# A change to a kernel

A Trainium2 kernel in Tile for eight cores. Each change is traced through the code before it is run; then its result is given, and at the end why.

## The inputs

From the reference program:

~~~python
kernel_name = 'mk_xattn_ffn_d1_seqx_r4_ef2cb3'
~~~

The reference program's inputs, by name, type and shape, before any split over the cores:

~~~text
x: bfloat16 [16, 256, 512]
fside_S2_0: bfloat16 [256]
ctx_2048: bfloat16 [16, 256, 512]
L0_xattn_k: bfloat16 [32, 512]
L0_ffn_gate_w: bfloat16 [64, 512]
L0_ffn_gate_up_proj: bfloat16 [64, 512, 384]
L0_ffn_down_proj: bfloat16 [64, 192, 512]
L0_ffn_shared_gate_w: bfloat16 [384, 512]
L0_ffn_shared_up_w: bfloat16 [384, 512]
L0_ffn_shared_down_w: bfloat16 [512, 384]
~~~

## The kernel

This version passes the check below. Parts that the changes do not touch are left out, as marked.

~~~python
import concourse.bass as bass
from concourse import mybir
from concourse.libnrt import PhysicalAddress, get_dma_mask_from_physical, logical_to_physical_core_id
from concourse.masks import make_identity
F16 = mybir.dt.float16
BF = mybir.dt.bfloat16
F32 = mybir.dt.float32
I32 = mybir.dt.int32
U32 = mybir.dt.uint32
ALU = mybir.AluOpType
ACT = mybir.ActivationFunctionType
AX = mybir.AxisListType
MESH = ("core_a", "core_b", "hbm")
NB, NH, NI, L, P = 16, 4, 8, 512, 128
NL = 11
NE = NB - NL
PL, PE_ = 8 * NL, 16 * NE
CAP = 56
W = 520
EPS = 1e-5
def input_shard_spec():
    return {
        "x": (None, MESH, None),
        "ctx_2048": (None, MESH, None),
        "fside_S2_0": (MESH,),
        "L0_xattn_k": (MESH, None),
        "L0_ffn_gate_up_proj": (MESH, None, None),
        "L0_ffn_down_proj": (MESH, None, None),
    }
def kernel(tc, ins, outs):
# ... lines 31 to 37 left out
    kp = nc.dram_tensor("kpad", [NH, 640], BF)
    agd = nc.dram_tensor("agd", [8, NH, P, L], F16)
    snd = nc.dram_tensor("snd", [2048 + 1024, W], BF)
    x2d = nc.dram_tensor("x2d", [NH * P, L], BF)
    dense = nc.dram_tensor("dense", [4096 + 1024, L], BF)
    from contextlib import ExitStack
    def rev(ap):
        return ap[:, ::-1]
    with ExitStack() as es:
# ... lines 47 to 51 left out
        def pst(shape, dt, tag, bufs):
            return ps.tile(shape, dt, name=tag, tag=tag, bufs=bufs)
        zk = cst.tile([NH, 128], BF, name="zk")
        nc.vector.memset(zk[:], 0.0)
        wz = cst.tile([P, L], F16, name="wz")
        nc.vector.memset(wz[:], 0.0)
        x_sb = cst.tile([P, NH, L], BF, name="x_sb", tag="rc0")
        c_sb = cst.tile([P, NH, L], BF, name="c_sb", tag="rc1")
        T = cst.tile([P, NH, L], BF, name="T", tag="rc2")
        kap = kp[:, :]
        skb = cst.tile([P, 32], BF, name="skb")
        gw = yp.tile([64, L], BF, name="gw")
        sgw = yp.tile([P, 3, L], BF, name="sgw")
        suw = yp.tile([P, 3, L], BF, name="suw")
        sdw = cst.tile([P, 4, 384], BF, name="sdw")
        wgu = [cst.tile([P, 2, 4, 2, 192], BF, name="wgu%d" % q, tag="big%d" % q) for q in range(4)]
        sls = [cst.tile([P, 2, P], F16, name="sl%d" % q) for q in range(2)]
        wdn = cst.tile([P, 8, 2, L], BF, name="wdn")
        zt = yp.tile([P, 4, W], BF, name="zt")
        def load_xc(h):
            nc.sync.dma_start(out=x_sb[:, h, :], in_=x_d[:, h * NI:(h + 1) * NI, :].rearrange("b i l -> i b l"))
            nc.sync.dma_start(out=c_sb[:, h, :], in_=c_d[:, h * NI:(h + 1) * NI, :].rearrange("b i l -> i b l"))
        with tc.manual_schedule(engines={mybir.EngineType.SP, mybir.EngineType.Activation}):
            nc.scalar.dma_start(out=kp[:, 128:640], in_=k_d[:, :])
            warm = cst.tile([NH, 1], F32, name="warm")
# ... lines 77 to 93 left out
        idh = cst.tile([P, P], F16, name="idh")
        idb = cst.tile([P, P], BF, name="idb")
        E = cst.tile([P, NB], F16, name="E")
        Sel = cst.tile([P, 8 * 144], F16, name="Sel")
        Mi = cst.tile([P, NI], F32, name="Mi")
        skm = cst.tile([P, NH, NI], F32, name="skm")
        skp = cst.tile([P, NH], F32, name="skp")
        Bo = cst.tile([P, NH, P], F16, name="Bo")
        U = cst.tile([P, P], F16, name="U")
        Ui = cst.tile([P, P], F16, name="Ui")
        io_t = cst.tile([P, 32], F32, name="io_t")
        io_p = cst.tile([P, 1], F32, name="io_p")
        io_1 = cst.tile([P, P, 4], BF, name="io_1")
        th = cst.tile([P, 4], F32, name="th")
        io_e = cst.tile([P, P, 8], F16, name="io_e")
        dump = cst.tile([P, 8], F32, name="dump")
        pi = cst.tile([P, 1], I32, name="pi")
        pr = cst.tile([P, 2], I32, name="pr")
        prf = cst.tile([P, 2], F32, name="prf")
        E8 = cst.tile([P, 8], F32, name="E8")
        R8 = cst.tile([P, P], F16, name="R8")
        rs2 = cst.tile([P, 4, 8], F16, name="rs2")
        rst = cst.tile([P, 8, 32], F16, name="rst")
        RH = cst.tile([P, 8, 36], F16, name="RH")
        SH = cst.tile([P, P], F16, name="SH")
        mhalf = cst.tile([P, 1], F32, name="mhalf")
        ones = cst.tile([P, 1], F32, name="ones")
        gwT = cst.tile([P, 4, 64], BF, name="gwT")
        eb = cst.tile([P, 8, W], BF, name="eb")
        xe = cst.tile([PE_, 2, L], BF, name="xe")
        xq = cst.tile([PL, 4, L], BF, name="xq")
        fe = cst.tile([PE_, 2, L], BF, name="fe")
        falle = cst.tile([PE_, 2, 8, L], BF, name="falle")
        def keep_warm(n):
            hot = pst([P, L], F32, "sm", 1)
            for _ in range(n):
                nc.tensor.matmul(hot[:], lhsT=wz[:, 0:P], rhs=wz[:], start=True, stop=True)
        def const_0():
            nc.gpsimd.memset(mhalf[:], -0.5)
            nc.gpsimd.memset(ones[:], 1.0)
            nc.gpsimd.memset(idh[:], 0.0)
            nc.gpsimd.affine_select(out=idh[:], in_=idh[:], pattern=[[-1, P]], compare_op=ALU.not_equal, fill=1.0, base=0, channel_multiplier=1)
            nc.vector.memset(Sel[:], 0.0)
        def const_1():
            with nc.allow_low_precision(reason="0/1 entries"):
                nc.vector.tensor_reduce(out=E[:], in_=idh[:].rearrange("p (i b) -> p b i", b=NB), axis=AX.X, op=ALU.add)
            nc.vector.tensor_copy(Sel[:].rearrange("p (j x) -> p j x", x=144)[:, :, 0:NB], E[:].unsqueeze(1).to_broadcast([P, NI, NB]))
            nc.vector.tensor_copy(idb[:], idh[:])
        def const_2():
            nc.vector.tensor_reduce(out=Mi[:], in_=idh[:].rearrange("p (i b) -> p i b", b=NB), axis=AX.X, op=ALU.add)
            nc.vector.tensor_tensor(out=skm[:], in0=skb[:].rearrange("p (h i) -> p h i", i=NI), in1=Mi[:].unsqueeze(1).to_broadcast([P, NH, NI]), op=ALU.mult)
            nc.vector.tensor_reduce(out=skp[:], in_=skm[:], axis=AX.X, op=ALU.add)
        def const_Bo(h):
            nc.gpsimd.tensor_scalar(out=Bo[:, h, :].rearrange("p (j b) -> p j b", b=NB), in0=E[:].unsqueeze(1).to_broadcast([P, NI, NB]), scalar1=skp[:, h:h + 1], scalar2=None, op0=ALU.mult)
        def const_3():
            tg = pst([P, 4, 64], BF, "sm", 1)
            for f in range(4):
                nc.tensor.transpose(tg[:, f, :], gw[:, f * P:(f + 1) * P], idb[0:64, 0:64])
            nc.scalar.copy(gwT[:], tg[:])
        def const_4():
            nc.gpsimd.memset(zt[:], 0.0)
            nc.gpsimd.memset(eb[:, :, L:W], 0.0)
            for q in range(2):
                nc.sync.dma_start(out=wdn[0:64, q * 4:(q + 1) * 4, 1, :], in_=zt[0:64, :, 0:L])
            for q in range(4):
                nc.sync.dma_start(out=snd[q * 512:(q + 1) * 512, :].rearrange("(p a) f -> p a f", a=4), in_=zt[:])
        def const_5():
# ... lines 161 to 168 left out
            nc.gpsimd.iota(io_p[:], pattern=[[1, 1]], base=0, channel_multiplier=1, allow_small_or_imprecise_dtypes=True)
            nc.gpsimd.iota(th[:], pattern=[[1, 4]], base=0, channel_multiplier=0, allow_small_or_imprecise_dtypes=True)
            nc.gpsimd.iota(io_1[:], pattern=[[1, P], [0, 4]], base=1, channel_multiplier=0, allow_small_or_imprecise_dtypes=True)
            nc.gpsimd.iota(dump[:], pattern=[[128, 8]], base=2048, channel_multiplier=1, allow_small_or_imprecise_dtypes=True)
            nc.gpsimd.iota(pi[:], pattern=[[1, 1]], base=0, channel_multiplier=1)
        def const_6():
# ... lines 175 to 182 left out
            nc.vector.tensor_reduce(out=E8[:], in_=idh[:].rearrange("p (b r) -> p r b", r=8), axis=AX.X, op=ALU.add)
            nc.vector.tensor_tensor(out=R8[:].rearrange("p (b r) -> p b r", r=8), in0=U[:].rearrange("p (b r) -> p b r", r=8), in1=E8[:].unsqueeze(1).to_broadcast([P, 16, 8]), op=ALU.mult)
            nc.vector.tensor_copy(prf[:], pr[:])
            nc.vector.tensor_copy(RH[:, :, 33:35], prf[:].unsqueeze(1).to_broadcast([P, 8, 2]))
        WT_g = cst.tile([P, 4, 384], BF, name="WT_g")
        WT_u = cst.tile([P, 4, 384], BF, name="WT_u")
        WT_d = cst.tile([P, 3, L], BF, name="WT_d")
        def weight_T(blocks, tag="y", bufs=2, size=8):
            t = pst([P, size, P], BF, tag, bufs)
            q, todo = 0, []
            for src, dst, n, a in blocks:
                for f in range(n):
                    nc.tensor.transpose(t[:, q + f, :], src[:, a, f * P:(f + 1) * P], idb[:])
                todo.append((dst[:, :, a * P:(a + 1) * P], t[:, q:q + n, :], t))
                q += n
            return todo
        def weight_cp(todo):
            for dst, src, t in todo:
                nc.scalar.copy(dst, src)
        xnT = cst.tile([P, 4, NH, P], F16, name="xnT", tag="rc3")
        x2b = yp.tile([P, NH, L], BF, name="x2b")
        S = cst.tile([64, NB, NH, NI], BF, name="S")
        RT = cst.tile([P, 8, 32], BF, name="RT")
        rs_x = cst.tile([P, NH], F32, name="rs_x")
        mv_x = cst.tile([P, NH, 2], F32, name="mv_x")
        hq = cst.tile([P, 3, 4, PL], F16, name="hq")
        he = cst.tile([P, 3, 2, PE_], F16, name="he")
        vs, crs, ws, vcT, css, accs, xns, lgs, mxs, nms, exs, sms, rss, mvs, wts = ({} for _ in range(15))
        kvs, ys, yes, ycs = {}, {}, {}, {}
        def stats_x(h):
            st = wk.tile([P, 6], F32, name="stx")
            nc.vector.bn_stats(out=st[:], in_=x_sb[:, h, :])
            nc.vector.bn_aggr(out=mv_x[:, h, :], in_=st[:])
            nc.vector.tensor_scalar(out=rs_x[:, h:h + 1], in0=mv_x[:, h, 1:2], scalar1=EPS, scalar2=None, op0=ALU.add)
            nc.gpsimd.tensor_tensor(out=rs_x[:, h:h + 1], in0=rs_x[:, h:h + 1], in1=mhalf[:], op=ALU.pow)
        def prep(h):
            crs[h] = yp.tile([P, L], F16, name="cr", bufs=2)
            nc.gpsimd.tensor_copy(crs[h][:], c_sb[:, h, ::-1])
            vs[h] = yp.tile([P, L], F16, name="v", bufs=2)
            nc.vector.tensor_scalar(out=vs[h][:], in0=x_sb[:, h, ::-1], scalar1=mv_x[:, h, 0:1], scalar2=rs_x[:, h:h + 1], op0=ALU.subtract, op1=ALU.mult)
        def prep_w(h):
            ws[h] = yp.tile([P, L], F16, name="w_", bufs=2)
            nc.gpsimd.tensor_tensor(out=ws[h][:], in0=vs[h][:], in1=crs[h][:], op=ALU.mult)
        def prep_T(h):
            t = pst([P, 8, P], F16, "tp", 1)
            for m in range(4):
                nc.tensor.transpose(t[:, m, :], vs[h][:, (3 - m) * P:(4 - m) * P], idh[:])
            for m in range(4):
                nc.tensor.transpose(t[:, 4 + m, :], crs[h][:, (3 - m) * P:(4 - m) * P], idh[:])
            vcT[h] = yp.tile([P, 8, P], F16, name="vcT", bufs=2)
            nc.scalar.copy(vcT[h][:], t[:])
        def kv(s):
            h, g = divmod(s, 4)
            kvs[s] = yp.tile([P, 4, 2, P], F16, name="KV", bufs=4)
            for jj in range(2):
                j = g * 2 + jj
                va = vcT[h][:, 0:4, :].rearrange("p m (i b) -> p m i b", b=NB)
                ca = vcT[h][:, 4:8, j * 16:(j + 1) * 16].unsqueeze(2).to_broadcast([P, 4, NI, NB])
                nc.vector.tensor_tensor(out=kvs[s][:, :, jj, :].rearrange("p m (i b) -> p m i b", b=NB), in0=va, in1=ca, op=ALU.mult)
        def Y(s):
            h, g = divmod(s, 4)
            y = ys[s] = pst([P, 2, L], F32, "y", 2)
            for jj in range(2):
                for m in range(4):
                    nc.tensor.matmul(y[:, jj, m * P:], lhsT=kvs[s][:, m, jj, :], rhs=T[:, h, 0:L - m * P], start=(m == 0), stop=(m == 3), skip_group_check=True)
        def YE(s):
            yes[s] = yp.tile([P, 2, L], F16, name="ye", bufs=3)
            nc.scalar.copy(yes[s][:], ys[s][:])
        def YC(s):
            h, g = divmod(s, 4)
            ycs[s] = yp.tile([P, 2, L], F16, name="yc", bufs=3)
            nc.vector.tensor_tensor(out=ycs[s][:], in0=yes[s][:], in1=c_sb[:, h, :].unsqueeze(1).to_broadcast([P, 2, L]), op=ALU.mult)
        def SL(s):
            h, g = divmod(s, 4)
            if g == 0:
                accs[h] = pst([P, L], F32, "acc", 2)
                nc.tensor.matmul(accs[h][:], lhsT=idb[:], rhs=x_sb[:, h, :], start=True, stop=False)
            if g == 3:
                nc.tensor.matmul(accs[h][:], lhsT=idh[:], rhs=css[h][:], start=False, stop=False)
            for jj in range(2):
                j = g * 2 + jj
                nc.tensor.matmul(accs[h][:], lhsT=Sel[:, j * P:(j + 1) * P], rhs=ycs[s][:, jj, :], start=False, stop=(j == 7))
        def SP(h):
            sp_ = pst([P, L], F32, "sm", 1)
            nc.tensor.matmul(sp_[:], lhsT=Bo[:, h, :], rhs=ws[h][:], start=True, stop=True)
            lgs["sp"] = sp_
        def CS(h):
            css[h] = yp.tile([P, L], F16, name="cs", bufs=2)
            nc.vector.tensor_tensor(out=css[h][:], in0=lgs["sp"][:, ::-1], in1=c_sb[:, h, :], op=ALU.mult)
        def ln_a(h):
            st = wk.tile([P, 6], F32, name="bst")
            mvs[h] = wk.tile([P, 2], F32, name="bmv")
            rss[h] = wk.tile([P, 1], F32, name="brs")
            nc.vector.bn_stats(out=st[:], in_=accs[h][:])
            nc.vector.bn_aggr(out=mvs[h][:], in_=st[:])
            nc.vector.tensor_scalar(out=rss[h][:], in0=mvs[h][:, 1:2], scalar1=EPS, scalar2=None, op0=ALU.add)
            nc.gpsimd.tensor_tensor(out=rss[h][:], in0=rss[h][:], in1=mhalf[:], op=ALU.pow)
        n_ag = [0]
        def ln_b(h, cc):
            nb = wk.tile([P, 1], F32, name="nb")
            nc.vector.scalar_tensor_tensor(out=nb[:], in0=mvs[h][:, 0:1], scalar=-1.0, in1=rss[h][:], op0=ALU.mult, op1=ALU.mult)
            xns[h] = yp.tile([P, L], F16, name="xn", bufs=2)
            nc.scalar.activation(out=xns[h][:], in_=accs[h][:], func=ACT.Identity, bias=nb[:], scale=rss[h][:])
            n_ag[0] += cc.remote_dma_broadcast_einops(agd[:, h, :, :], xns[h][:], remote_sem=sem_ag, repeat="R p l -> S R p l")
            if h < 3:
                put_x2(h)
        def put_x2(h):
            nc.scalar.copy(x2b[:, h, :], accs[h][:])
            nc.sync.dma_start(out=x2d[h * P:(h + 1) * P, :], in_=x2b[:, h, :])
        def g_T(h):
            t3 = pst([P, 4, P], F16, "tp", 1)
            for m in range(4):
                nc.tensor.transpose(t3[:, m, :], xns[h][:, m * P:(m + 1) * P], idh[:])
            nc.scalar.copy(xnT[:, :, h, :], t3[:])
        def g_lg(h):
            lg = lgs[h] = pst([P, 64], F32, "sm", 1)
            for f in range(4):
                nc.tensor.matmul(lg[:], lhsT=xnT[:, f, h, :], rhs=gwT[:, f, :], start=(f == 0), stop=(f == 3))
            mxs[h] = wk.tile([P, 8], F32, name="mx")
            nc.vector.max(out=mxs[h][:], in_=lg[:])
            nms[h] = wk.tile([P, 1], F32, name="nm")
            nc.vector.tensor_scalar(out=nms[h][:], in0=mxs[h][:, 0:1], scalar1=-1.0, scalar2=None, op0=ALU.mult)
        def g_ex(h):
            exs[h] = wk.tile([P, 64], F32, name="ex")
            sms[h] = wk.tile([P, 1], F32, name="smx")
            nc.scalar.activation(out=exs[h][:], in_=lgs[h][:], func=ACT.Exp, bias=nms[h][:], scale=1.0, accum_out=sms[h][:])
        def g_wt(h):
            rc = wk.tile([P, 1], F32, name="rc")
            nc.vector.reciprocal(rc[:], sms[h][:])
            nc.vector.tensor_scalar(out=exs[h][:], in0=exs[h][:], scalar1=rc[:], scalar2=1e-30, op0=ALU.mult, op1=ALU.max)
            wts[h] = wk.tile([P, 64], BF, name="wt")
            nc.vector.scalar_tensor_tensor(out=wts[h][:], in0=lgs[h][:], scalar=mxs[h][:, 5:6], in1=exs[h][:], op0=ALU.is_ge, op1=ALU.mult)
        def g_S(h):
            t4 = pst([64, P], BF, "sm", 1)
            nc.tensor.transpose(t4[:], wts[h][:], idb[:])
            nc.vector.tensor_copy(S[:, :, h, :].rearrange("e b j -> e j b"), t4[:].rearrange("e (j b) -> e j b", b=NB))
        def sh_mm(dst, W, a, lo, hi):
            for f in range(4):
                nc.tensor.matmul(dst[:, lo:hi], lhsT=W[:, f, a * P:(a + 1) * P], rhs=xnT[:, f].rearrange("p h t -> p (h t)")[:, lo:hi], start=(f == 0), stop=(f == 3))
        with tc.collective(replica_groups=G8, shared_outs=[agd[:], RT[:]], sems=2) as cc:
            sem_ag, sem_rt = cc.sems
            with tc.manual_schedule(engines={mybir.EngineType.PE, mybir.EngineType.DVE, mybir.EngineType.Activation, mybir.EngineType.Pool}):
# ... lines 325 to 336 left out
                for s in range(16):
# ... lines 338 to 369 left out
                    elif g == 2:
# ... lines 371 to 380 left out
                        if h >= 2:
                            g_S(h - 2)
                    else:
                        YC(s - 1)
                        if s + 2 < 16:
# ... lines 386 to 397 left out
                g_lg(2)
                weight_cp(weight_T([(sgw, WT_g, 4, 0), (sgw, WT_g, 4, 1)]))
                SL(14)
                g_ex(2)
                SL(15)
                ln_a(3)
                todo = weight_T([(suw, WT_u, 4, 0), (suw, WT_u, 4, 1), (sgw, WT_g, 4, 2), (suw, WT_u, 4, 2)], size=16)
                weight_cp(todo[0:2])
                g_wt(2)
                ln_b(3, cc)
                g_S(2)
                gu_p = pst([P, 2, L], F32, "y", 2)
                sh_mm(gu_p[:, 0, :], WT_g, 0, 0, 384)
                g_T(3)
                sh_mm(gu_p[:, 1, :], WT_u, 0, 0, 256)
                g_lg(3)
                sh_mm(gu_p[:, 1, :], WT_u, 0, 256, 512)
                sh_mm(gu_p[:, 0, :], WT_g, 0, 384, 512)
                g_ex(3)
                weight_cp(todo[2:4])
# ... lines 418 to 421 left out
            for w in range(2):
                nc.sync.dma_start(out=xe[:, w, :], in_=x2d[:, :].rearrange("(w t b) l -> w t b l", w=2, b=NB)[w][:, NL:NB])
            for q in range(4):
                nc.sync.dma_start(out=xq[:, q, :], in_=x2d[:, :].rearrange("(m q b) l -> q m b l", q=4, b=NB)[q][:, 0:NL])
# ... lines 426 to 431 left out
        wgB = fl.tile([P, 8, 4, 2, 64], BF, name="wgB")
        M = cst.tile([P, 8, 32], F16, name="M")
        C = cst.tile([P, 8, 32], F16, name="C")
        ge = cst.tile([P, 2, P, 8], F16, name="ge")
        be = cst.tile([P, 2, 8], F16, name="be")
        RHd = cst.tile([P, 8, 36], F16, name="RHd")
        RTw = cst.tile([P, 2, 8, 32], F16, name="RTw")
        Cb = RH[:, :, 0:32]
        Gs = cst.tile([P, 8, 4], F32, name="Gs")
        cm = cst.tile([P, 8, 31], F32, name="cm")
        eq = cst.tile([P, 8, 32], F32, name="eq")
        u_ = cst.tile([P, 8], F32, name="u_")
        row = cst.tile([P, 8], F32, name="row")
        gi = cst.tile([P, 8], I32, name="gi")
        sr = cst.tile([P, 8], F32, name="sr")
        si = cst.tile([P, 8], I32, name="si")
        ww = cst.tile([P, 8], F32, name="ww")
        gx = cst.tile([P, 8, L], F16, name="gx")
        K = cst.tile([P, 8, 32], F16, name="K")
        cnt = cst.tile([P, 4, 8], F16, name="cnt")
        ci = cst.tile([P, 4, 8], F16, name="ci")
        RB = cst.tile([P, 8, 4], F16, name="RB")
        RBd = cst.tile([P, 8, 4], F16, name="RBd")
        bf_ = cst.tile([P, 8, 32], F16, name="bf_")
        D4 = cst.tile([P, 8, 4], F32, name="D4")
        uq = cst.tile([P, 8], F32, name="uq")
        bd = cst.tile([P, 8, 31], F16, name="bd")
        ui = cst.tile([P, 8], I32, name="ui")
        Bs = cst.tile([P, 8, 4], F32, name="Bs")
        g4 = cst.tile([P, 8, 4], F32, name="g4")
        hp_ = cst.tile([P, 8], F32, name="hp_")
        cv = cst.tile([P, 8], F32, name="cv")
        pos = cst.tile([P, 8], F32, name="pos")
        okv = cst.tile([P, 8], F32, name="okv")
        ov = cst.tile([P, 8], BF, name="ov")
        ovs = cst.tile([P, 8, 8], BF, name="ovs")
        ovn = cst.tile([P, 1], F32, name="ovn")
        ovi = cst.tile([1, 1], I32, name="ovi")
        giu, siu = gi[:].bitcast(U32), si[:].bitcast(U32)
        agf = agd[:].rearrange("r h p l -> (r h p) l")
        HV = (slice(0, 4), slice(4, 8))
        def early(ap):
            return ap.rearrange("p (m q b) -> p m q b", q=4, b=NB)[:, :, :, 0:NL]
        def late(ap):
            return ap.rearrange("p (t b) -> p t b", b=NB)[:, :, NL:NB]
        def by_q(ap):
            return ap.rearrange("p q (m b) -> p m q b", b=NL)
        def by_w(ap):
            return ap.rearrange("p w (t b) -> p (w t) b", b=NE)
        def sh_silu(gu_p):
            sg = wk.tile([P, 512], F16, name="sg")
            nc.scalar.activation(out=sg[:], in_=gu_p[:, 0, :], func=ACT.Silu)
            return sg
        def sh_mul(a, gu_p, sg):
            nc.vector.tensor_tensor(out=by_q(hq[:, a]), in0=early(gu_p[:, 1, :]), in1=early(sg[:]), op=ALU.mult)
            nc.vector.tensor_tensor(out=by_w(he[:, a]), in0=late(gu_p[:, 1, :]), in1=late(sg[:]), op=ALU.mult)
        with tc.manual_schedule(engines={mybir.EngineType.PE, mybir.EngineType.DVE, mybir.EngineType.Activation, mybir.EngineType.Pool}):
            for e in range(5):
                nc.gpsimd.tensor_copy(wgB[:, e], wgu[e // 2][:, e % 2, :, :, P:192])
            gu1 = pst([P, 2, L], F32, "y", 2)
            sh_mm(gu1[:, 0, :], WT_g, 1, 0, 512)
            todo = weight_T([(sdw, WT_d, 3, 0), (sdw, WT_d, 3, 1)], "tp", 1) + weight_T([(sdw, WT_d, 3, 2), (sdw, WT_d, 3, 3)], "acc", 2)
            sg0 = sh_silu(gu_p)
            weight_cp(todo)
            del todo
            nc.vector.tensor_scalar(out=M[:], in0=RT[:], scalar1=0.0, scalar2=None, op0=ALU.is_gt)
            nc.vector.tensor_tensor_scan(out=C[:].rearrange("p e t -> p (e t)"), data0=rst[:].rearrange("p e t -> p (e t)"), data1=M[:].rearrange("p e t -> p (e t)"), initial=0.0, op0=ALU.mult, op1=ALU.add)
            bp = pst([P, 2, 8], F32, "sm", 1)
            nc.tensor.matmul(bp[:, 0, :], lhsT=U[:], rhs=C[:, :, 31], start=True, stop=True)
            nc.tensor.matmul(bp[:, 1, :], lhsT=Ui[:], rhs=C[:, :, 31], start=True, stop=True)
            sh_mm(gu1[:, 1, :], WT_u, 1, 0, 512)
            nc.vector.tensor_scalar(out=be[:], in0=bp[:], scalar1=255.0, scalar2=None, op0=ALU.min)
            nc.vector.tensor_copy(RH[:, :, 32], be[:, 0, :])
            nc.vector.tensor_tensor(out=Cb, in0=C[:], in1=be[:, 0, :].unsqueeze(2).to_broadcast([P, 8, 32]), op=ALU.add)
            nc.vector.tensor_tensor(out=ge[:, 0], in0=io_e[:], in1=be[:, 0, :].unsqueeze(1).to_broadcast([P, P, 8]), op=ALU.is_ge)
            dp = pst([P, 8, 36], F32, "sm", 1)
            nc.tensor.matmul(dp[:].rearrange("p e c -> p (e c)"), lhsT=SH[:], rhs=RH[:].rearrange("p e c -> p (e c)"), start=True, stop=True)
            nc.scalar.copy(RHd[:], dp[:])
            sh_mul(0, gu_p, sg0)
            Gp = pst([P, 8, 36], F32, "acc", 2)
            for e in range(8):
                nc.tensor.matmul(Gp[:, e, :], lhsT=ge[:, 0, :, e], rhs=RHd[:, e, :], start=True, stop=True)
            gu2 = pst([P, 2, L], F32, "y", 2)
            sh_mm(gu2[:, 0, :], WT_g, 2, 0, 512)
            sh_mm(gu2[:, 1, :], WT_u, 2, 0, 512)
            sg1 = sh_silu(gu1)
            nc.scalar.copy(RTw[:, 0], RT[:])
            nc.scalar.mul(RTw[:, 1], RT[:], -1.0)
            nc.vector.tensor_scalar(out=cm[:], in0=Gp[:, :, 0:31], scalar1=io_p[:], scalar2=None, op0=ALU.is_le)
            nc.vector.tensor_reduce(out=u_[:], in_=cm[:], axis=AX.X, op=ALU.add)
            nc.vector.scalar_tensor_tensor(out=row[:], in0=u_[:], scalar=16.0, in1=Gp[:, :, 33], op0=ALU.mult, op1=ALU.add)
            nc.vector.tensor_tensor(out=gi[:], in0=row[:], in1=Gp[:, :, 34], op=ALU.add)
            nc.scalar.copy(bf_[:], Gp[:, :, 0:32])
            nc.scalar.copy(Gs[:, :, 0:3], Gp[:, :, 32:35])
            sg2 = sh_silu(gu2)
            gath = [nc.gpsimd.indirect_dma_start(out=gx[:, e, :], out_offset=None, in_=agf,
                                                 in_offset=bass.IndirectOffsetOnAxis(ap=giu[:, e:e + 1], axis=0)) for e in range(8)]
            for e in range(5, 8):
                nc.gpsimd.tensor_copy(wgB[:, e], wgu[e // 2][:, e % 2, :, :, P:192])
            nc.vector.tensor_tensor(out=ge[:, 1], in0=io_e[:], in1=be[:, 1, :].unsqueeze(1).to_broadcast([P, P, 8]), op=ALU.is_ge)
            Gt = pst([P, 8, 32], F32, "acc", 2)
            for e in range(8):
                for w in range(2):
                    nc.tensor.matmul(Gt[:, e, :], lhsT=ge[:, w, :, e], rhs=RTw[:, w, e, :], start=(w == 0), stop=(w == 1))
            sh_mul(1, gu1, sg1)
            sh_mul(2, gu2, sg2)
            nc.vector.tensor_scalar(out=Gs[:, :, 3], in0=Gp[:, :, 31], scalar1=io_p[:], scalar2=None, op0=ALU.is_gt)
            fep = pst([PE_, 2, L], F32, "y", 2)
            def base_rows(w):
                for a in range(3):
                    nc.tensor.matmul(fep[:, w, :], lhsT=he[:, a, w, :], rhs=WT_d[:, a, :], start=(a == 0), stop=False)
                nc.tensor.matmul(fep[:, w, :], lhsT=idb[0:PE_, 0:PE_], rhs=xe[:, w, :], start=False, stop=True)
            def weights():
                nc.vector.tensor_tensor(out=eq[:], in0=io_t[:].unsqueeze(1).to_broadcast([P, 8, 32]), in1=u_[:].unsqueeze(2).to_broadcast([P, 8, 32]), op=ALU.is_equal)
                nc.vector.tensor_tensor(out=eq[:], in0=Gt[:], in1=eq[:], op=ALU.mult)
            def weights_sum():
                nc.vector.tensor_reduce(out=ww[:], in_=eq[:], axis=AX.X, op=ALU.add)
                nc.vector.tensor_tensor(out=ww[:], in0=ww[:], in1=Gs[:, :, 3], op=ALU.mult)
            def bucket_1():
                nc.vector.scalar_tensor_tensor(out=K[:], in0=Cb, scalar=128.0, in1=M[:], op0=ALU.is_le, op1=ALU.mult)
                with nc.allow_low_precision(reason="counts up to 8"):
                    nc.vector.tensor_reduce(out=cnt[:].rearrange("p q e -> p e q"), in_=K[:].rearrange("p e (m q) -> p e q m", q=4), axis=AX.X, op=ALU.add)
                nc.vector.tensor_tensor_scan(out=ci[:].rearrange("p q e -> p (q e)"), data0=rs2[:].rearrange("p q e -> p (q e)"), data1=cnt[:].rearrange("p q e -> p (q e)"), initial=0.0, op0=ALU.mult, op1=ALU.add)
            bk = pst([P, 3, 32], F32, "acc", 2)
            rp, db, Bp = bk[:, 0, 0:NH], bk[:, 1, :], bk[:, 2, :].rearrange("p (e q) -> p e q", q=NH)
            def bucket_2():
                nc.tensor.matmul(rp, lhsT=R8[:], rhs=ci[:, :, 7], start=True, stop=True)
                nc.vector.tensor_tensor(out=ci[:], in0=ci[:], in1=cnt[:], op=ALU.subtract)
                nc.vector.tensor_tensor(out=RB[:], in0=ci[:].rearrange("p q e -> p e q"), in1=rp.unsqueeze(1).to_broadcast([P, 8, NH]), op=ALU.add)
            def bucket_2b():
                nc.tensor.matmul(db, lhsT=SH[:], rhs=RB[:].rearrange("p e q -> p (e q)"), start=True, stop=True)
                nc.scalar.copy(RBd[:].rearrange("p e q -> p (e q)"), db)
            def bucket_3():
                nc.vector.tensor_tensor(out=bd[:], in0=bf_[:, :, 1:32], in1=bf_[:, :, 0:31], op=ALU.subtract)
                nc.vector.tensor_tensor(out=bf_[:, :, 0], in0=bf_[:, :, 0], in1=Gs[:, :, 0], op=ALU.subtract)
                nc.vector.tensor_copy(ui[:], u_[:])
                nc.vector.tensor_copy(bf_[:, :, 1:32], bd[:])
            def bucket_3b():
                for e in range(8):
                    nc.tensor.matmul(Bp[:, e, :], lhsT=ge[:, 0, :, e], rhs=RBd[:, e, :], start=True, stop=True)
                nc.vector.tensor_scalar(out=ui[:], in0=ui[:], scalar1=3, scalar2=None, op0=ALU.bitwise_and)
                nc.vector.tensor_tensor(out=row[:], in0=row[:], in1=Gs[:, :, 2], op=ALU.add)
                nc.vector.tensor_tensor(out=bf_[:, :, 0:31], in0=bf_[:, :, 0:31], in1=cm[:], op=ALU.mult)
                nc.vector.tensor_copy(uq[:], ui[:])
                nc.vector.memset(bf_[:, :, 31:32], 0.0)
            def bucket_4():
                nc.vector.tensor_reduce(out=D4[:], in_=bf_[:].rearrange("p e (m q) -> p e q m", q=4), axis=AX.X, op=ALU.add)
                nc.vector.tensor_tensor(out=g4[:], in0=uq[:].unsqueeze(2).to_broadcast([P, 8, NH]), in1=th[:].unsqueeze(1).to_broadcast([P, 8, NH]), op=ALU.is_equal)
                nc.vector.tensor_tensor(out=cv[:], in0=u_[:], in1=uq[:], op=ALU.subtract)
                nc.vector.tensor_tensor(out=D4[:], in0=Bp, in1=D4[:], op=ALU.add)
                nc.vector.scalar_tensor_tensor(out=cv[:], in0=cv[:], scalar=NL / 4.0, in1=Gs[:, :, 2], op0=ALU.mult, op1=ALU.add)
            def bucket_5():
                nc.vector.tensor_tensor(out=Bs[:], in0=D4[:], in1=g4[:], op=ALU.mult)
                nc.vector.tensor_scalar(out=eb[:, :, L], in0=cv[:], scalar1=1.0, scalar2=None, op0=ALU.add)
                nc.vector.tensor_reduce(out=pos[:], in_=Bs[:], axis=AX.X, op=ALU.add)
                nc.vector.scalar_tensor_tensor(out=hp_[:], in0=Gs[:, :, 2], scalar=NL - 0.5, in1=Gs[:, :, 3], op0=ALU.is_le, op1=ALU.mult)
            def bucket_6():
                nc.vector.scalar_tensor_tensor(out=sr[:], in0=Gs[:, :, 1], scalar=CAP / 512.0, in1=pos[:], op0=ALU.mult, op1=ALU.add)
                nc.vector.scalar_tensor_tensor(out=okv[:], in0=pos[:], scalar=CAP - 0.5, in1=hp_[:], op0=ALU.is_le, op1=ALU.mult)
                nc.vector.scalar_tensor_tensor(out=sr[:], in0=uq[:], scalar=8.0 * CAP, in1=sr[:], op0=ALU.mult, op1=ALU.add)
                nc.vector.tensor_tensor(out=ov[:], in0=Gs[:, :, 3], in1=okv[:], op=ALU.subtract)
                nc.vector.tensor_tensor(out=sr[:], in0=sr[:], in1=dump[:], op=ALU.subtract)
                nc.vector.tensor_tensor(out=sr[:], in0=sr[:], in1=okv[:], op=ALU.mult)
                nc.vector.tensor_tensor(out=si[:], in0=sr[:], in1=dump[:], op=ALU.add)
            gxTs, gus, hds, scat = {}, {}, {}, []
            def x_T(e):
                t = pst([P, 4, P], F16, "sm" if e % 2 else "tp", 1)
                for f in range(4):
                    nc.tensor.transpose(t[:, f, :], gx[:, e, :].rearrange("s (p a) -> s a p", a=4)[:, f, :], idh[:])
                gxTs[e] = wk.tile([P, 4, P], F16, name="gxT")
                nc.vector.tensor_copy(gxTs[e][:], t[:])
            def x_gu(e):
                gy = pst([P, 2, L], F32, "y", 2)
                gu = gy[:, 0, 0:384].rearrange("p (a t) -> p a t", a=3)
                for a in range(3):
                    for f in range(4):
                        w = wgu[e // 2][:, e % 2, f, a, 0:P] if a < 2 else wgB[:, e, f].rearrange("p k c -> p (k c)")
                        nc.tensor.matmul(gu[:, a, :], lhsT=w, rhs=gxTs[e][:, f, :], start=(f == 0), stop=(f == 3))
                sl = sls[e % 2]
                nc.scalar.activation(out=sl[:, 0, :], in_=gu[:, 0, :], func=ACT.Silu)
                nc.scalar.activation(out=sl[64:P, 1, :], in_=gu[0:64, 2, :], func=ACT.Silu)
                gus[e] = gu
            def x_hd(e):
                hds[e] = wk.tile([P, 2, P], F16, name="hd")
                nc.vector.tensor_tensor(out=hds[e][:], in0=gus[e][:, 1:3, :], in1=sls[e % 2][:], op=ALU.mult)
            def x_dn(e):
                eo = pst([P, L], F32, "acc", 2)
                nc.tensor.matmul(eo[:], lhsT=hds[e][:, 0, :], rhs=wdn[:, e, 0, :], start=True, stop=False)
                nc.tensor.matmul(eo[:], lhsT=hds[e][:, 1, :], rhs=wdn[:, e, 1, :], start=False, stop=True)
                nc.scalar.activation(out=eb[:, e, 0:L], in_=eo[:], func=ACT.Copy, scale=ww[:, e:e + 1])
            def x_sc(e):
                d = nc.gpsimd.indirect_dma_start(out=snd[:, :], out_offset=bass.IndirectOffsetOnAxis(ap=siu[:, e:e + 1], axis=0),
                                                 in_=eb[:, e, :], in_offset=None)
                for p in scat:
                    tc.declare_no_dep(d.ins, p.ins, reason="the rows of two experts' slots differ")
                scat.append(d)
            base_rows(0)
            bucket_1()
            x_T(0)
            weights()
            base_rows(1)
            for w in range(2):
                nc.scalar.copy(fe[:, w, :], fep[:, w, :])
            bucket_2()
            weights_sum()
        falls = [fl.tile([PL, 8, L], BF, name="fall%d" % q) for q in range(4)]
        rcv = [cst.tile([2 * CAP, 4, W], BF, name="rcv%d" % q, tag="rc%d" % q) for q in range(4)]
        fin = cst.tile([P, NH, L], BF, name="fin")
        def put_late(w):
            return nc.sync.dma_start(out=out[:, :, :].rearrange("b (r w t) l -> w t b r l", w=2, t=16)[w][:, NL:NB], in_=falle[:, w])
        with tc.collective(replica_groups=G8, shared_outs=[r[:] for r in rcv] + [ovs[:], falle[:]] + [f[:] for f in falls], sems=10) as cc:
            with tc.manual_schedule(engines={mybir.EngineType.PE, mybir.EngineType.DVE, mybir.EngineType.Activation, mybir.EngineType.Pool, mybir.EngineType.SP}):
                for e in range(8):
                    if e == 0:
                        x_gu(0)
                        x_T(1)
                        bucket_2b()
                        x_hd(0)
                        n1 = cc.remote_dma_broadcast_einops(falle[:], fe[:], remote_sem=cc.sems[4], repeat="R p w l -> S p w R l")
                        for p in gath:
                            tc.add_manual_dep(cc.last_trigger.ins, p.ins.name, mybir.DependencyInfo(mybir.DependencyClass.Sync, mybir.DependencyReason.DATA), reason="the queues are the gathers' first")
                        cc.wait_inc(cc.sems[4], n1, acquire=[falle[:]])
                    else:
                        if e + 1 < 8:
                            x_T(e + 1)
# ... lines 657 to 682 left out
                def send(q):
                    return cc.remote_dma_broadcast_einops(rcv[q][:], snd[q * 8 * CAP:(q + 1) * 8 * CAP, :], remote_sem=cc.sems[q], rearrange="R (S a k) n -> S (k R) a n", sizes={"a": 4})
                def exchange(q):
                    n1 = send(q)
                    for p in scat:
                        tc.add_manual_dep(cc.last_trigger.ins, p.ins.name, mybir.DependencyInfo(mybir.DependencyClass.Sync, mybir.DependencyReason.DATA), reason="every expert's rows")
                    cc.wait_inc(cc.sems[q], n1, acquire=[rcv[q][:]])
                def combine(q):
                    cl = wk.tile([2 * CAP, 4], BF, name="cl")
                    nc.vector.tensor_copy(cl[:], rcv[q][:, :, L])
                    oh = wk.tile([2 * CAP, PL, 4], BF, name="oh")
                    nc.vector.tensor_tensor(out=oh[:], in0=io_1[0:2 * CAP, 0:PL], in1=cl[:].unsqueeze(1).to_broadcast([2 * CAP, PL, 4]), op=ALU.is_equal)
                    for a in range(4):
                        nc.tensor.matmul(os_[q][:], lhsT=oh[:, :, a], rhs=rcv[q][:, a, 0:L], start=False, stop=(a == 3))
                    nc.scalar.copy(fin[0:PL, q, :], os_[q][:])
                def own(q):
                    return nc.vector.tensor_copy(falls[q][:, 0], fin[0:PL, q])
# ... lines 700 to 702 left out
                for q in range(4):
                    o = pst([PL, L], F32, "acc" if q < 2 else "y", 2)
                    os_.append(o)
                    for a in range(3):
                        nc.tensor.matmul(o[:], lhsT=hq[:, a, q, :], rhs=WT_d[:, a, :], start=(a == 0), stop=False)
                    nc.tensor.matmul(o[:], lhsT=idb[0:PL, 0:PL], rhs=xq[:, q, :], start=False, stop=False)
                keep_warm(8)
                combine(0)
# ... lines 711 to 714 left out
            def collect(qs, first=False):
                for arm in tc.SwitchCoreId([mybir.EngineType.Pool, mybir.EngineType.SP], n=512):
# ... lines 717 to 720 left out
                    for q in qs:
                        if first and q == 1:
                            n1 = send(3)
                        if rank == 0:
                            if first and q == 0:
                                d = put_late(1)
                                tc.add_manual_dep(d.ins, own0.ins.name, mybir.DependencyInfo(mybir.DependencyClass.Sync, mybir.DependencyReason.DATA), reason="not before the exchange")
                            cc.wait_inc(cc.sems[6 + q], total, acquire=[falls[q][:]])
                            nc.sync.dma_start(out=out[:, :, :].rearrange("b (r m q) l -> q m b r l", m=8, q=4)[q][:, 0:NL], in_=falls[q][:])
                        else:
                            cc.remote_dma(falls[q][:, rank], fin[0:PL, q], remote_sem=cc.sems[6 + q], pid=pa.pnc, routing_id=pa.rid,
                                          dma_engine_mask=get_dma_mask_from_physical(arm.pa.phys, phys[0]))
                if first:
                    cc.wait_inc(cc.sems[3], n1, acquire=[rcv[3][:]])
            collect([0, 1], True)
            with tc.manual_schedule(engines={mybir.EngineType.PE, mybir.EngineType.DVE, mybir.EngineType.Activation, mybir.EngineType.Pool, mybir.EngineType.SP}):
                combine(3)
                own(2)
                own(3)
                nc.vector.tensor_reduce(out=ovn[:], in_=ovs[:].rearrange("p r e -> p (r e)"), axis=AX.X, op=ALU.add)
                on_ = pst([1, 1], F32, "sm", 1)
                nc.tensor.matmul(on_[:], lhsT=ovn[:], rhs=ones[:], start=True, stop=True)
                nc.vector.tensor_copy(ovi[:], on_[:])
            collect([2, 3])
        full = nc.values_load(ovi[:], min_val=0, max_val=65536)
        with tc.If(full > 0):
            fs, fi = cst.tile([P, 8], F32, name="fs"), cst.tile([P, 8], I32, name="fi")
            rout = cst.tile([P, NH, L], BF, name="rout", tag="gx")
            x2r = cst.tile([P, NH, L], BF, name="x2r", tag="rc0")
            zr = cst.tile([P, 4, L], BF, name="zr", tag="rc1")
            fallf = [cst.tile([P, 8, L], BF, name="fallf%d" % h, tag="big%d" % h) for h in range(NH)]
# ... lines 752 to 756 left out
            nc.vector.tensor_tensor(out=fs[:], in0=row[:], in1=dump[:], op=ALU.subtract)
            nc.vector.tensor_tensor(out=fs[:], in0=fs[:], in1=Gs[:, :, 3], op=ALU.mult)
            nc.vector.tensor_tensor(out=fi[:], in0=fs[:], in1=dump[:], op=ALU.add)
            fiu = fi[:].bitcast(U32)
# ... lines 761 to 766 left out
            hid = cst.tile([P, 3, NH * P], F16, name="hid", tag="rc3")
            for a in range(3):
                nc.vector.tensor_copy(early(hid[:, a, :]), by_q(hq[:, a]))
                nc.vector.tensor_copy(late(hid[:, a, :]), by_w(he[:, a]))
            for h in range(NH):
                o = pst([P, L], F32, "acc", 2)
                for a in range(3):
                    nc.tensor.matmul(o[:], lhsT=hid[:, a, h * P:(h + 1) * P], rhs=WT_d[:, a, :], start=(a == 0), stop=False)
                nc.tensor.matmul(o[:], lhsT=idb[:], rhs=x2r[:, h, :], start=False, stop=True)
                nc.vector.tensor_tensor(out=fin[:, h, :], in0=o[:], in1=rout[:, h, :], op=ALU.add)
            with tc.collective(replica_groups=G8, shared_outs=[f[:] for f in fallf], sems=1) as cc:
# ... lines 778 to 782 left out
~~~

## The check

Each version is built for the chip and then run in the instruction-level simulator with its race detector on. The run must end, and the outputs must be finite and agree with the reference within bounds. A version can fail by a data race, a semaphore race, a deadlock, NaN or inf, wrong values, a read of memory that it has not written, or a refusal by the build. The simulator fills memory that was never written with NaN and refuses most reads of bytes that still belong to an earlier tile. Tile gives a tile its slot at its first write; tiles of one tag take their slots in the order in which the code first writes them, while other ready work may be reordered; a deadlock over slots is found when the kernel is built. The race detector takes semaphore waits and drains, with what follows from them, as order. Queue order serves between TensorE's matmuls and transposes, except in the row-tile case below; on another engine it does not order a compute instruction's write after an earlier compute instruction's read, whatever the distance. It also counts as data races, when nothing orders them, two engines on one PSUM bank and 32-partition quadrant, reads included; two matmuls from different row tiles of one tiling mode into one bank and quadrant; and two Pool instructions in which different Q7 cores both read or both write the same 16 partitions, the cores being counted from each operand's start partition. A wait on an engine's compute instruction covers its earlier compute instructions. Most reads of SBUF or PSUM bytes last written under another tensor's name are refused, padding included.

## Change 1, to the kernel above

~~~diff
--- before.py
+++ after.py
@@ -480,18 +480,18 @@
             return ap.rearrange("p w (t b) -> p (w t) b", b=NE)
         def sh_silu(gu_p):
             sg = wk.tile([P, 512], F16, name="sg")
-            nc.scalar.activation(out=sg[:], in_=gu_p[:, 0, :], func=ACT.Silu)
+            nc.scalar.activation(out=sg[:], in_=gu_p, func=ACT.Silu)
             return sg
         def sh_mul(a, gu_p, sg):
-            nc.vector.tensor_tensor(out=by_q(hq[:, a]), in0=early(gu_p[:, 1, :]), in1=early(sg[:]), op=ALU.mult)
-            nc.vector.tensor_tensor(out=by_w(he[:, a]), in0=late(gu_p[:, 1, :]), in1=late(sg[:]), op=ALU.mult)
+            nc.vector.tensor_tensor(out=by_q(hq[:, a]), in0=early(gu_p), in1=early(sg[:]), op=ALU.mult)
+            nc.vector.tensor_tensor(out=by_w(he[:, a]), in0=late(gu_p), in1=late(sg[:]), op=ALU.mult)
         with tc.manual_schedule(engines={mybir.EngineType.PE, mybir.EngineType.DVE, mybir.EngineType.Activation, mybir.EngineType.Pool}):
-            for e in range(5):
+            for e in range(2):
                 nc.gpsimd.tensor_copy(wgB[:, e], wgu[e // 2][:, e % 2, :, :, P:192])
             gu1 = pst([P, 2, L], F32, "y", 2)
             sh_mm(gu1[:, 0, :], WT_g, 1, 0, 512)
             todo = weight_T([(sdw, WT_d, 3, 0), (sdw, WT_d, 3, 1)], "tp", 1) + weight_T([(sdw, WT_d, 3, 2), (sdw, WT_d, 3, 3)], "acc", 2)
-            sg0 = sh_silu(gu_p)
+            sg0 = sh_silu(gu_p[:, 0, :])
             weight_cp(todo)
             del todo
             nc.vector.tensor_scalar(out=M[:], in0=RT[:], scalar1=0.0, scalar2=None, op0=ALU.is_gt)
@@ -507,43 +507,49 @@
             dp = pst([P, 8, 36], F32, "sm", 1)
             nc.tensor.matmul(dp[:].rearrange("p e c -> p (e c)"), lhsT=SH[:], rhs=RH[:].rearrange("p e c -> p (e c)"), start=True, stop=True)
             nc.scalar.copy(RHd[:], dp[:])
-            sh_mul(0, gu_p, sg0)
+            sh_mul(0, gu_p[:, 1, :], sg0)
+            nc.gpsimd.tensor_tensor(out=ge[:, 1], in0=io_e[:], in1=be[:, 1, :].unsqueeze(1).to_broadcast([P, P, 8]), op=ALU.is_ge)
+            gu2g, gu2u = pst([P, 512], F32, "tp", 1), pst([P, 512], F32, "acc", 2)
+            def gu2_mm(dst, W, f):
+                nc.tensor.matmul(dst[:], lhsT=W[:, f, 2 * P:3 * P], rhs=xnT[:, f].rearrange("p h t -> p (h t)"), start=(f == 0), stop=(f == 3))
+            gu2_mm(gu2g, WT_g, 0)
+            gu2_mm(gu2g, WT_g, 1)
             Gp = pst([P, 8, 36], F32, "acc", 2)
             for e in range(8):
                 nc.tensor.matmul(Gp[:, e, :], lhsT=ge[:, 0, :, e], rhs=RHd[:, e, :], start=True, stop=True)
-            gu2 = pst([P, 2, L], F32, "y", 2)
-            sh_mm(gu2[:, 0, :], WT_g, 2, 0, 512)
-            sh_mm(gu2[:, 1, :], WT_u, 2, 0, 512)
-            sg1 = sh_silu(gu1)
+            gu2_mm(gu2g, WT_g, 2)
+            gu2_mm(gu2g, WT_g, 3)
+            for f in range(4):
+                gu2_mm(gu2u, WT_u, f)
+            sg1 = sh_silu(gu1[:, 0, :])
             nc.scalar.copy(RTw[:, 0], RT[:])
             nc.scalar.mul(RTw[:, 1], RT[:], -1.0)
+            sg2 = sh_silu(gu2g[:])
             nc.vector.tensor_scalar(out=cm[:], in0=Gp[:, :, 0:31], scalar1=io_p[:], scalar2=None, op0=ALU.is_le)
             nc.vector.tensor_reduce(out=u_[:], in_=cm[:], axis=AX.X, op=ALU.add)
             nc.vector.scalar_tensor_tensor(out=row[:], in0=u_[:], scalar=16.0, in1=Gp[:, :, 33], op0=ALU.mult, op1=ALU.add)
             nc.vector.tensor_tensor(out=gi[:], in0=row[:], in1=Gp[:, :, 34], op=ALU.add)
             nc.scalar.copy(bf_[:], Gp[:, :, 0:32])
             nc.scalar.copy(Gs[:, :, 0:3], Gp[:, :, 32:35])
-            sg2 = sh_silu(gu2)
             gath = [nc.gpsimd.indirect_dma_start(out=gx[:, e, :], out_offset=None, in_=agf,
                                                  in_offset=bass.IndirectOffsetOnAxis(ap=giu[:, e:e + 1], axis=0)) for e in range(8)]
-            for e in range(5, 8):
+            for e in range(2, 8):
                 nc.gpsimd.tensor_copy(wgB[:, e], wgu[e // 2][:, e % 2, :, :, P:192])
-            nc.vector.tensor_tensor(out=ge[:, 1], in0=io_e[:], in1=be[:, 1, :].unsqueeze(1).to_broadcast([P, P, 8]), op=ALU.is_ge)
-            Gt = pst([P, 8, 32], F32, "acc", 2)
+            Gt = pst([P, 2, L], F32, "y", 2)[:, 0, 0:256].rearrange("p (e c) -> p e c", c=32)
             for e in range(8):
                 for w in range(2):
                     nc.tensor.matmul(Gt[:, e, :], lhsT=ge[:, w, :, e], rhs=RTw[:, w, e, :], start=(w == 0), stop=(w == 1))
-            sh_mul(1, gu1, sg1)
-            sh_mul(2, gu2, sg2)
+            sh_mul(1, gu1[:, 1, :], sg1)
+            sh_mul(2, gu2u[:], sg2)
             nc.vector.tensor_scalar(out=Gs[:, :, 3], in0=Gp[:, :, 31], scalar1=io_p[:], scalar2=None, op0=ALU.is_gt)
             fep = pst([PE_, 2, L], F32, "y", 2)
-            def base_rows(w):
-                for a in range(3):
-                    nc.tensor.matmul(fep[:, w, :], lhsT=he[:, a, w, :], rhs=WT_d[:, a, :], start=(a == 0), stop=False)
-                nc.tensor.matmul(fep[:, w, :], lhsT=idb[0:PE_, 0:PE_], rhs=xe[:, w, :], start=False, stop=True)
+            def base_rows(w, steps):
+                for a in steps:
+                    lhsT, rhs = (he[:, a, w, :], WT_d[:, a, :]) if a < 3 else (idb[0:PE_, 0:PE_], xe[:, w, :])
+                    nc.tensor.matmul(fep[:, w, :], lhsT=lhsT, rhs=rhs, start=(a == 0), stop=(a == 3))
             def weights():
                 nc.vector.tensor_tensor(out=eq[:], in0=io_t[:].unsqueeze(1).to_broadcast([P, 8, 32]), in1=u_[:].unsqueeze(2).to_broadcast([P, 8, 32]), op=ALU.is_equal)
-                nc.vector.tensor_tensor(out=eq[:], in0=Gt[:], in1=eq[:], op=ALU.mult)
+                nc.vector.tensor_tensor(out=eq[:], in0=Gt, in1=eq[:], op=ALU.mult)
             def weights_sum():
                 nc.vector.tensor_reduce(out=ww[:], in_=eq[:], axis=AX.X, op=ALU.add)
                 nc.vector.tensor_tensor(out=ww[:], in0=ww[:], in1=Gs[:, :, 3], op=ALU.mult)
@@ -625,11 +631,12 @@
                 for p in scat:
                     tc.declare_no_dep(d.ins, p.ins, reason="the rows of two experts' slots differ")
                 scat.append(d)
-            base_rows(0)
+            base_rows(0, range(4))
+            base_rows(1, range(2))
             bucket_1()
             x_T(0)
             weights()
-            base_rows(1)
+            base_rows(1, range(2, 4))
             for w in range(2):
                 nc.scalar.copy(fe[:, w, :], fep[:, w, :])
             bucket_2()
~~~

### Trace

1. Hunks in the diff's order.
 - `sh_silu` and `sh_mul` now take an access pattern instead of a tile.
 - The first `wgB` loop shrinks from `range(5)` to `range(2)`; `sg0` gets `gu_p[:, 0, :]`.
 - `ge[:, 1]` moves from DVE to Pool, ahead of the gathers.
 - `gu2` (tag "y", two banks) becomes `gu2g` (tag "tp", one bank) and `gu2u` (tag "acc", one bank). `gu2_mm` splits its steps around the `Gp` matmuls.
 - `sg2` moves earlier on Activation, ahead of the `bf_` and `Gs` copies.
 - The late `wgB` loop becomes `range(2, 8)`.
 - `Gt` moves from "acc" to the first bank of a "y" tile, as an AP.
 - `base_rows` takes `steps`; row 1 is split around `x_T(0)`.

2. Shapes. `gu_p[:, 0, :]` and `gu1[:, 1, :]` are [128, 512] F32, as are `gu2g[:]` and `gu2u[:]`. `early(ap)` splits 512 as m=8, q=4, b=16 and keeps b 0..10; `late` splits it as 32 by 16. Both accept any [P, 512] pattern. `sg` is [P, 512] and the activation input is [P, 512]. This fits.

3. `gu2_mm` arithmetic. It uses `W[:, f, 2 * P:3 * P]`, columns 256..383 of 384, which equals `a*P:(a+1)*P` at a=2. The moving operand is all 512 columns of `xnT[:, f]`. f=0 starts, f=3 stops. For gate: f=0, 1, then eight `Gp` matmuls, then f=2, 3. For up: f=0..3 in a row. The sums match the old `sh_mm` calls.

4. Does the `Gp` interruption spoil the open `gu2g` group? The Trainium skill's PSUM page says a starting matmul clears bits only over its own 2 KiB bank. `Gp` lies in "acc", `gu2g` in "tp": different banks. The partial sum of f=0, 1 survives, and f=2, 3 add onto it.

5. Bank sizes. "y" is 2 bufs of 4 KiB (4 banks), "acc" 2, "sm" 1, "tp" 1: eight banks. `gu2g` and `gu2u` are 512*4 = 2048 bytes, one bank each. `Gt` takes a [P, 2, L] F32 tile, the usual 4 KiB. `Gt` columns 0:256 hold e*32..e*32+31 up to 255, inside the first bank. No growth.

6. Tag "tp" order of first writes: `weight_T` of `sdw` 0 and 1, `gu2g`, `x_T(0)`.
 - `gu2g` waits for `weight_cp(todo)`, which on Activation follows `sg0` only; the transposes it reads are already ahead on PE.
 - `x_T(0)` waits for `sg2 = sh_silu(gu2g[:])`. On Activation, `sg2` follows `sg1` and the `RTw` copies, which need `gu1` and `RT`. Nothing there waits for `x_T(0)`. No cycle.

7. Tag "acc": `gu2u` is requested by `pst` before `Gp`, yet `Gp` is written first. Does that invert the slots? The slot comes at the first write, so the order is `weight_T` (2, 3), `Gp`, `gu2u`, `bk`, `eo`.
 - `weight_T`'s tile is freed by `weight_cp`, emitted before both; the older `acc` tile belongs to the attention phase. `Gp` and `gu2u` take these two slots.
 - `bk` is first written in `bucket_2`. By then `Gp`'s last read (`Gs[:, :, 3]` on DVE) and `gu2u`'s last (`sh_mul(2, ...)`) are both earlier on DVE, and `bucket_2` is later on PE.
 - `eo` of expert 0 takes the other slot. The old sequence `Gp`, `Gt`, `bk`, `eo` had the same length.

8. Tag "y": `gu_p`, `gu1`, `Gt`, `fep`, `gy` of expert 0.
 - `Gt` takes `gu_p`'s slot; its readers `sg0` and `sh_mul(0, ...)` precede it.
 - `fep` takes `gu1`'s slot after `sg1` and `sh_mul(1, ...)`, both emitted earlier.
 - `gy` needs `Gt` or `fep` freed. `Gt` ends with `in0=Gt` in `weights()`, which DVE runs right after the `x_T(0)` copy and before anything that waits on `x_gu(0)`. `fep` ends with the `fe` copies. No cycle.

9. `Gt` keeps only an AP; could the unnamed tile be released before `weights()`? `x_gu` does likewise: `gy` is local, and `gus[e]` holds just its AP for `x_hd`. Dependencies come from accesses, and a release depends on all accessors. This closes.

10. Could `sg2` deadlock through the `wk` tag "sg"? The buffer count of `wk` is not printed. With two, `sg2` waits for `sh_mul(0, ...)`, emitted before `gu2g`. With one, it waits for `sh_mul(1, ...)`, which on DVE follows `cm`, `u_`, `row` and `gi`; these need `Gp` from PE, not the later Activation copies. With either count it drains.

11. `ge[:, 1]` on Pool. Operands: `io_e` F16 SBUF, `be[:, 1, :]` F16 SBUF, output F16 SBUF. `be` is written by DVE from `bp` (PSUM), so Pool touches no PSUM. The broadcast is a zero step in a middle dim, dim 0 remaining the partition. Is `is_ge` accepted there? The Trainium skill does not list the tensor-tensor ALU ops per engine; the printed code runs `mult` and `pow` on Pool and a comparison inside `affine_select`. No printed rule forbids it; a small doubt remains.

12. Pool hazards. Neighbours: `wgB` copies 0 and 1 before, gathers after. All operands start at partition 0 with 128 partitions, so each Q7 core keeps its own 16. `ge[:, 1]` occupies bytes 2048..4095 of each `ge` row, DVE's `ge[:, 0]` bytes 0..2047. `be` is not rewritten. The `Gt` matmuls at w=1 read `ge[:, 1]`; that PE read after a Pool write is a tracked dependency across engines. Pool waits for `be` only, so no loop forms with `gi`.

13. `wgB`: first loop e=0, 1; second e=2..7; together all eight, each once. `x_gu(0)` reads `wgB[:, 0]` written in the first loop. `x_gu(2)` reads `wgB[:, 2]`, copied after the gathers are issued; that read comes much later in code and waits for the copy. Sources `wgu[e // 2]` stay live until the experts run.

14. PSUM sharing between engines. `Gp` is read by DVE (`cm`, `row`, `gi`), then Activation (`bf_`, `Gs`), then DVE again; one tensor, one bank, so Tile serializes them, with program order unchanged. `gu1` is split by bank: Activation reads bank 0, DVE bank 1. `gu2g` goes PE to Activation, `gu2u` PE to DVE, `Gt` PE to DVE. No new pair is unordered.

15. `base_rows`. Row 0 runs a=0..3; row 1 runs a=0, 1, then after `x_T(0)` a=2, 3. At a=3 the operands are `idb[0:PE_, 0:PE_]` and `xe[:, w, :]`, with `stop=(a == 3)`. The transposes of `x_T(0)` clear bits only in "tp"; `fep[:, 1, :]` is a separate "y" bank. All eight matmuls precede the `fe` copies. `he[:, 2]` comes from `sh_mul(2, ...)`, ahead of `base_rows(0, ...)`.

16. Partly left out: const_5 and const_6 (which build `io_e`, `U`, `SH`) and collect; none is altered.

17. Forecast: a pass. The riskiest new access is `gu2u`, requested before `Gp` but written after it in the same tag; the slot-at-first-write rule and `sh_mul(2, gu2u[:], sg2)` ahead of `bucket_2` close it. The remaining doubt is a refusal of `is_ge` on Pool, then an unseen slot wait.

Verdict before the run: it passes the check (chance of passing: 83 in 100).

### Result

The version was refused by the build.

~~~text
AssertionError: tensor_tensor on nc.gpsimd: is_ge with in0 dt.float16, in1 dt.float16 and out dt.float16 has no Pool-engine datapath: with a floating-point out the Pool engine runs only pow, or add, subtract and mult on floating-point inputs (neuron-cc: NCC_IBIR766 "the Pool engine only supports pow/add/subtract/mult for float TensorTensor", or NCC_IXCG966 / NCC_IXCG083 when in0 is a 32- or 64-bit integer); use nc.vector.tensor_tensor
~~~

## Trying a fix

Step 11 raised this doubt. The build's assertion refuses `is_ge` with float16 inputs and output on `nc.gpsimd`: the change's `ge[:, 1]` line, fed by `io_e` and `be`. Vector must compare instead; the old place after `gi` keeps the gathers' addresses ahead of it. No other printed Pool `tensor_tensor` line compares.

~~~diff
--- before.py
+++ after.py
@@ -509,5 +509,4 @@
             nc.scalar.copy(RHd[:], dp[:])
             sh_mul(0, gu_p[:, 1, :], sg0)
-            nc.gpsimd.tensor_tensor(out=ge[:, 1], in0=io_e[:], in1=be[:, 1, :].unsqueeze(1).to_broadcast([P, P, 8]), op=ALU.is_ge)
             gu2g, gu2u = pst([P, 512], F32, "tp", 1), pst([P, 512], F32, "acc", 2)
             def gu2_mm(dst, W, f):
@@ -536,4 +535,5 @@
             for e in range(2, 8):
                 nc.gpsimd.tensor_copy(wgB[:, e], wgu[e // 2][:, e % 2, :, :, P:192])
+            nc.vector.tensor_tensor(out=ge[:, 1], in0=io_e[:], in1=be[:, 1, :].unsqueeze(1).to_broadcast([P, P, 8]), op=ALU.is_ge)
             Gt = pst([P, 2, L], F32, "y", 2)[:, 0, 0:256].rearrange("p (e c) -> p e c", c=32)
             for e in range(8):
~~~

The same comparison ran on Vector in the passing kernel, so the refusal goes. It waits only for `be` and `io_e`, and precedes the `Gt` matmuls that read `ge[:, 1]`; no memory is added. The new risk lies in what the refusal hid: the slot waits of `gu2g`, `gu2u` and `Gt`, whose printed readers all precede the next tile's needs. The split groups use separate banks, so a pass is likely. Chance of passing: 88 in 100.

The patched version passed the check.

The run confirms that moving the `ge[:, 1]` comparison back to `nc.vector` clears the refusal, and no further fault shows in the check; the patched version was not run on a chip. The patch cures the fault. It gives up one part of the change: that comparison on Pool, issued ahead of the gathers. The `gu2g`, `gu2u`, `Gt`, `base_rows` and `wgB` edits remain, passed together but not tested alone.

## Why change 1 failed

The deciding rule comes from the build's message: with a floating-point output, a Pool `tensor_tensor` runs only `pow`, or `add`, `subtract` and `mult` on floating-point inputs. A comparison is outside that set, whatever its shapes, slots and order. Before the change the same expression ran as `nc.vector.tensor_tensor`, and that engine protected it; the printed Pool `tensor_tensor` calls used only `pow` and `mult`.

On a chip. The build refuses this version, so no program exists and nothing reaches a chip.

The trace in hindsight. Step 11 went wrong. It asked the right question, "Is `is_ge` accepted there?", then let it pass with "No printed rule forbids it; a small doubt remains". It weighed `mult`, `pow` and "a comparison inside `affine_select`" as support, but `affine_select` is a different instruction and shows nothing about a comparison in `tensor_tensor`.

The printed code gave a warning: before the change every printed `nc.gpsimd.tensor_tensor` uses `ALU.mult` or `ALU.pow`, while every printed `is_ge`, `is_le`, `is_gt` and `is_equal` is on `nc.vector`, this line included. That pattern does not prove the rule, but it made the engine swap the riskiest edit. Step 17 named `gu2u` the riskiest new access and kept the Pool comparison as a remaining doubt.

The patched version keeps the slots, banks and split accumulation groups of steps 4 to 8 and 15, and it passed with them. The refused build had tested none of them.

To carry over. When an elementwise instruction moves from `nc.vector` to `nc.gpsimd`, check its ALU operation together with its dtypes: with a floating-point output, a Pool `tensor_tensor` is limited to `pow`, or `add`, `subtract` and `mult` on floating-point inputs.
